# A change to a kernel

A Trainium2 kernel in raw Bass. Each change is traced through the code before it is run; then its result is given, and at the end why.

## The inputs

From the reference program:

~~~python
kernel_name = 'mk_conv_attn_hybrid_d2_conv_nchw256_r4_436eb7'
~~~

The reference program's inputs, by name, type and shape:

~~~text
x: float32 [16, 64, 16, 16]
L0_conv_W1: float32 [64, 64]
L0_conv_b1: float32 [64]
L0_conv_Wl: float32 [9, 256, 128]
L0_conv_bl: float32 [9, 128]
L0_conv_Wr: float32 [9, 256, 128]
L0_conv_Wf: float32 [128, 256]
L0_conv_bf: float32 [256]
L0_conv_W2: float32 [64, 64]
L0_conv_b2: float32 [64]
L1_attn_W_in: float32 [64, 256]
L1_attn_b_in: float32 [256]
L1_attn_W_conv: float32 [128, 128]
L1_attn_b_conv: float32 [128]
L1_attn_A_log: float32 [128, 16]
L1_attn_W_bc: float32 [128, 32]
L1_attn_b_bc: float32 [32]
L1_attn_W_dt: float32 [128, 128]
L1_attn_b_dt: float32 [128]
L1_attn_W_out: float32 [128, 64]
L1_attn_b_out: float32 [64]
L1_ffn_Wr: float32 [64, 8]
L1_ffn_br: float32 [8]
L1_ffn_ln_g: float32 [8, 64]
L1_ffn_ln_b: float32 [8, 64]
L1_ffn_W1: float32 [8, 64, 256]
L1_ffn_b1: float32 [8, 256]
L1_ffn_W2: float32 [8, 256, 64]
L1_ffn_b2: float32 [8, 64]
~~~

## The kernel

This version passes the check below. Parts that the changes do not touch are left out, as marked.

~~~python
import concourse.bass as bass
from concourse import mybir
from contextlib import ExitStack
B, D, HW = 16, 64, 256
HALF = B // 2
G = HALF
T = 2 * HW
HID, NODES, NE = 128, 64, 9
NODE = {"A": (0, 32), "B": (32, 48), "C": (48, 64)}
EDGES = [("A", "B"), ("B", "A"), ("A", "C"), ("C", "A"), ("B", "C"), ("C", "B"), ("A", "A"), ("B", "B"), ("C", "C")]
INNER, ST = 128, 16
BLK = INNER // ST
NBLK = INNER // BLK
SLOTS = NBLK // 2
CHUNKS = 4
BY_PE = (12, 13, 14, 15)
EXP_ORDER = (0, 1, 2, 3, 4, 5, 6, 7, 8, 9, 10, 12, 13, 11, 14, 15)
EXP, FH = 8, 256
KC = FH // 128
NROWS = EXP * KC + NE + 2 + 1 + 1 + 1 + EXP + 1 + EXP + EXP
EPS = 1e-5
R, _at = {}, 0
for _name, _n in (("b1", EXP * KC), ("bl", NE), ("b_in", 2), ("b_conv", 1), ("b_dt", 1),
                  ("b_out", 1), ("b2", EXP), ("cb2", 1), ("ln_g", EXP), ("ln_b", EXP)):
    R[_name] = _at
    _at += _n
assert _at == NROWS
SEMS = """ld_x0 ld_x1 ld_rows ld_wgn ld_wr ld_wl ld_wf ld_wssm ld_ffn ld_dup
pdt pu k_sel0 b0
gn_stat gn_agg gn_avg gn_dev gn_dsq gn_var gn_ln gn_rs gn_out
k_zero k_ident k_sel k_misc k_selu k_seld k_selw k_mask k_cw1 bbx bbcol
ht_mm ht_ev mu_ready wrs_ready o_mm c_mm bls_ready c_ev r_add r_ready out_mm out_ev y_mm res_ready
prep1 cols_ev wmt_ev a_exp a_neg a_selx prep2 wz bz b1c wbr ffn_g ffn_h ffn_l
cen1 sq1 var1 ln1 rs1 xn1 z_mm g_mm xc sg
dtz_mm b_mm c_rep_mm sp_abs sp_exp sp_ln sp_relu cs dt u dt_out u_out dt_in0 dt_in1 dt_in2 dt_pe u_in0 u_in1 u_in2 u_in3 col0 aexp
bm scan cm ysum
yg po t1 cen2 sq2 var2 ln2 rs2 lnq rq tn xn2 xh2 xl2
lg lgb m1 dd ex s1 ms1 o1 e2 m2 s2 s2r ms2 o2 den rden num wt wn vhi vlo wtr wtc wb_mm wb
f1 gl f2 me acc out_sem""".split()
def rep(ap, axis, n):
    v = ap.unsqueeze(axis)
    return v.broadcast_to([*v.shape[:axis], n, *v.shape[axis + 1:]])
def build(nc, x, cW1, cb1, Wl, bl, Wr, Wf, bf, cW2, cb2, W_in, b_in, W_conv, b_conv, A_log, W_bc, b_bc,
          W_dt, b_dt, W_out, b_out, fWr, fbr, ln_g, ln_b, W1, b1, W2, b2, out):
    fp32, f32r = mybir.dt.float32, mybir.dt.float32r
    ALU = mybir.AluOpType
    ACT = mybir.ActivationFunctionType
    AX = mybir.AxisListType.X
    dt_dram = nc.dram_tensor("dt_scratch", (2, BLK, NBLK, T), fp32, kind="Internal").ap()
    u_dram = nc.dram_tensor("u_scratch", (2, BLK, NBLK, T), fp32, kind="Internal").ap()
    ctx = ExitStack()
    with ctx:
        def sb(name, shape, dt=fp32):
            return ctx.enter_context(nc.sbuf_tensor(name, shape, dt))
        S = {n: ctx.enter_context(nc.semaphore(n)) for n in SEMS}
        def since(eng, name, count):
            if count <= 0:
                return
            eng.wait_ge(S[name], count)
        def so_far(g, ahead):
            return min(g + ahead, G)
# ... lines 62 to 88 left out
        bbcol = sb("bbcol", [128, 2])
# ... lines 90 to 109 left out
        xnt = sb("xnt", [128, HW])
        xc = sb("xc", [128, 2, T])
        sg = sb("sg", [128, 3, T])
        sp = sb("sp", [128, T])
        rl = sb("rl", [128, T])
        u = rl
        dts = sb("dts", [128, 2, T])
        Cs = sb("Cs", [128, 2, T])
        av = sb("av", [128, NBLK, T])
        ub = sb("ub", [128, NBLK, T])
        RING = 8
        hs = sb("hs", [128, RING, 2, T])
        ygs = sb("ygs", [128, T])
        t1 = sb("t1s", [128, 2, HW])
        sq2 = sb("sq2s", [128, HW])
        rs2 = sb("rs2s", [128, HW])
        rqs = sb("rqs", [128, HW])
        tns = sb("tns", [128, HW])
        xnt2 = sb("xnt2", [64, T])
        X2 = sb("X2", [128, T], f32r)
        rt = sb("rt", [128, 12, 4, EXP])
        rv = sb("rv", [128, 8, 4])
        vv = sb("vv", [128, 2, 2, 2, EXP])
        wT = sb("wT", [32, HW], f32r)
        wbs = sb("wbs", [128, EXP, HW])
        hb = sb("hb", [128, 4, T])
        mes = sb("mes", [128, 4, HW])
        acc = sb("accs", [128, 2, HW])
        def within(buf, at, shape):
            n = 1
            for d in shape:
                n *= d
            names = "abcd"[:len(shape)]
            view = buf[:, at:at + n]
            if len(shape) > 1:
                view = view.rearrange("p (" + " ".join(names) + ") -> p " + " ".join(names), **dict(zip(names[1:], shape[1:])))
            return view, at + n
        gn = hs[:, :, :, :].rearrange("p a b t -> p (a b t)")[:, 0:HALF * HW].rearrange("p (b f) -> p b f", b=HALF)
        buf0 = av[:, :, :].rearrange("p m t -> p (m t)")
        buf1 = ub[:, :, :].rearrange("p m t -> p (m t)")
        sel0 = hs[:, RING - 1, :, :].rearrange("p a t -> p (a t)")[:, 0:4 * 128].rearrange("p (m n) -> p m n", m=4)
        B0 = hs[:, RING - 2, 0, :]
        W1g = wbs[:, :, :]
        W1r = hb[:, :, :].rearrange("p r t -> p (r t)").rearrange("p (e f) -> p e f", e=EXP)
        Wrs_raw, at = within(buf0, 0, [NE, 2, HID])
        Wls, at = within(buf0, at, [NE, 2, HID])
        hT, at = within(buf0, at, [2, B, NODES])
        Wrsum, at = within(buf1, 0, [3, 2, HID])
        rT, at = within(buf1, at, [B, NODES])
        selWf, at = within(buf1[0:32], at, [EXP, 2, 64])
        Wfs, at = within(buf1, at, [HW])
        bfs, at = within(buf1, at, [HW])
        Wcv, at = within(buf1, at, [INNER])
        Asel, at = within(buf1, at, [ST, BLK])
        cb1s, at = within(buf1, at, [NODES])
        cW1bd, at = within(buf1, at, [2 * NODES])
        rows, at = within(buf1[0:NROWS], at, [128])
        assert at <= NBLK * T
        P = ctx.enter_context(nc.psum_tensor("P", [128, 8, 512], fp32))
        BB = 2
        XD, XA, XB, XC, YS = 3, 4, 5, 6, 7
        v = nc.vector
        a_ = nc.scalar
        pe = nc.tensor
        gp = nc.gpsimd
        def node_edges(t):
            return [i for i, (_, d) in enumerate(EDGES) if d == t]
# ... lines 177 to 179 left out
        def step_out(eng, g, p):
            eng.wait_ge(S["dt"], g + 1)
            eng.dma_start(dt_dram[p].rearrange("e j t -> j e t"), dts[:, p, :]).then_inc(S["dt_out"], 16)
            eng.wait_ge(S["u"], g + 1)
            eng.dma_start(u_dram[p].rearrange("e j t -> j e t"), u[:, :]).then_inc(S["u_out"], 16)
        def loads(c, g):
            return 16 * (g if c == 0 else g + 1)
        def sp_spread(sp_, g, p):
# ... lines 188 to 193 left out
            for c in range(CHUNKS):
# ... lines 195 to 199 left out
                if 4 * c not in BY_PE:
                    sp_.dma_start(av[:, 4 * c:4 * c + 4, :], rep(dt_dram[p][:, 4 * c:4 * c + 4, :], 0, ST)).then_inc(S[f"dt_in{c}"], 16)
                if c == (g == 0):
                    sp_.wait_ge(S["u_out"], 16 * (g + 1))
                sp_.dma_start(ub[:, 4 * c:4 * c + 4, :], rep(u_dram[p][:, 4 * c:4 * c + 4, :], 0, ST)).then_inc(S[f"u_in{c}"], 16)
        def sp_out(sp_, g, p):
            sp_.wait_ge(S["acc"], EXP * (g + 1))
            for h in range(2):
                sp_.dma_start(ov[h, :, g:g + 1, :], acc[64 * h:64 * h + 64, p:p + 1, :]).then_inc(S["out_sem"], 16)
        @block.sync
        def _(sp_):
# ... lines 211 to 215 left out
            for h in range(2):
                sp_.dma_start(cW1bd[64 * h:64 * h + 64, NODES * h:NODES * h + NODES], cW1).then_inc(S["ld_wgn"], 16)
            sp_.dma_start(cb1s[:, :], rep(cb1, 0, 128)).then_inc(S["ld_wgn"], 16)
            for fh in range(2):
                sp_.dma_start(Wrs_raw[:, :, fh, :], Wr[:, 128 * fh:128 * fh + 128, :].rearrange("i f n -> f i n")).then_inc(S["ld_wr"], 16)
            for fh in range(2):
                sp_.dma_start(Wls[:, :, fh, :], Wl[:, 128 * fh:128 * fh + 128, :].rearrange("i f n -> f i n")).then_inc(S["ld_wl"], 16)
            sp_.dma_start(Wfs[:, :], Wf).then_inc(S["ld_wf"], 16)
            sp_.dma_start(bfs[:, :], rep(bf, 0, 128)).then_inc(S["ld_wf"], 16)
            def row(name, ap, off=0):
                sp_.dma_start(rows[R[name] + off:R[name] + off + ap.shape[0], 0:ap.shape[-1]], ap).then_inc(S["ld_rows"], 16)
# ... lines 227 to 244 left out
            for h in range(2):
                sp_.dma_start(Wrt[64 * h:64 * h + 64, h, :], fWr).then_inc(S["ld_dup"], 16)
            sp_.dma_start(brs[:, :], rep(fbr, 0, 128)).then_inc(S["ld_dup"], 16)
            for g in range(2):
                sp_spread(sp_, g, g % 2)
# ... lines 250 to 255 left out
        def step_input(eng, by, g, p):
            eng.wait_ge(S["sp_ln"], g + 1)
            eng.wait_ge(S["sp_relu"], g + 1)
            since(eng, "dt_out", 16 * (g - 1))
            since(eng, "dt_pe", len(BY_PE) * (g - 1))
            by.tensor_tensor(dts[:, p, :], rl[:, :], sp[:, :], ALU.add).then_inc(S["dt"], 1)
            eng.wait_ge(S["dt"], g + 1)
            by.tensor_tensor(u[:, :], dts[:, p, :], xc[:, p, :], ALU.mult).then_inc(S["u"], 1)
        def pool_restart(eng, g, c):
            if 4 * c not in BY_PE:
                since(eng, f"dt_in{c}", loads(c, g))
            gp.memset(av[:, 4 * c:4 * c + 4, :].rearrange("p m (h f) -> p m h f", h=2)[:, :, :, 0:1], 0.0).then_inc(S["col0"], 1)
        def pool_slot(eng, g, p, n):
            eng.wait_ge(S["scan"], SLOTS * g + n + 1)
            if n == 0:
                eng.wait_ge(S["cs"], g + 1)
            at = (SLOTS * g + n) % RING
            gp.tensor_tensor(hs[:, at, :, :], hs[:, at, :, :],
                             rep(Cs[:, p, :], 1, 2), ALU.mult).then_inc(S["cm"], 1)
        def pool_acc(eng, g, p, e):
            eng.wait_ge(S["me"], EXP * g + e + 1)
            if e == 0:
                since(eng, "out_sem", 32 * g)
                prev = t1[:, p, :]
            else:
                eng.wait_ge(S["acc"], EXP * g + e)
                prev = acc[:, p, :]
            gp.tensor_tensor(acc[:, p, :], prev, mes[:, e % 4, :], ALU.add).then_inc(S["acc"], 1)
        def pool_x2(eng, g):
            eng.wait_ge(S["xh2"], g + 1)
            eng.wait_ge(S["cm"], min(SLOTS * (g + 1) + 2, SLOTS * G))
            since(eng, "acc", EXP * g)
            gp.tensor_tensor(X2[64:128, :], xnt2[:, :], X2[0:64, :], ALU.subtract).then_inc(S["xl2"], 1)
        def pool_router(eng, g):
            eng.wait_ge(S["xl2"], g + 1)
            eng.wait_ge(S["o2"], g + 1)
            gp.tensor_tensor(rt[:, 9], rt[:, 8], rep(rv[:, 2], 2, EXP), ALU.mult).then_inc(S["num"], 1)
            eng.wait_ge(S["num"], g + 1)
            gp.tensor_tensor(rt[:, 10], rt[:, 9], rt[:, 4], ALU.add).then_inc(S["wt"], 1)
            eng.wait_ge(S["wt"], g + 1)
            eng.wait_ge(S["rden"], g + 1)
            gp.tensor_tensor(rt[:, 11], rt[:, 10], rep(rv[:, 5], 2, EXP), ALU.mult).then_inc(S["wn"], 1)
            eng.wait_ge(S["wn"], g + 1)
            w4 = rt[:, 11].rearrange("p (q h) e -> p q h e", h=2)
            since(eng, "wtr", 2 * g)
            gp.tensor_copy(vv[:, :, :, 0, :].bitcast(f32r), w4).then_inc(S["vhi"], 1)
            eng.wait_ge(S["vhi"], g + 1)
            gp.tensor_tensor(vv[:, :, :, 1, :], w4, vv[:, :, :, 0, :], ALU.subtract).then_inc(S["vlo"], 1)
        @block.gpsimd
        def _(eng):
# ... lines 306 to 343 left out
            for k, m in enumerate(BY_PE):
                gp.tensor_copy(selD[:, k, :].rearrange("p (s e) -> p s e", e=BLK),
                               rep(ident[:, BLK * m:BLK * m + BLK], 1, ST)).then_inc(S["k_seld"], 1)
            for m in range(4):
                gp.tensor_copy(sel0[:, m, :].rearrange("p (s e) -> p s e", e=BLK),
                               rep(ident[:, BLK * m:BLK * m + BLK], 1, ST)).then_inc(S["k_sel0"], 1)
            eng.wait_ge(S["ld_wr"], 32)
            for ti, t in enumerate("ABC"):
                e0, e1, e2 = node_edges(t)
                gp.tensor_tensor(Wrsum[:, ti], Wrs_raw[:, e0], Wrs_raw[:, e1], ALU.add).then_inc(S["wrs_ready"], 1)
            eng.wait_ge(S["wrs_ready"], 3)
            for ti, t in enumerate("ABC"):
                gp.tensor_tensor(Wrsum[:, ti], Wrsum[:, ti], Wrs_raw[:, node_edges(t)[2]], ALU.add).then_inc(S["wrs_ready"], 1)
            eng.wait_ge(S["ld_ffn"], 32)
            eng.wait_ge(S["cols_ev"], 1)
            gp.tensor_tensor(W1g[:, :, :], W1r[:, :, :], rep(cols[:, R["ln_g"]:R["ln_g"] + EXP], 2, FH),
                             ALU.mult).then_inc(S["ffn_g"], 1)
            eng.wait_ge(S["ffn_h"], 1)
            gp.tensor_tensor(W1L[:, :, :], W1g[:, :, :], W1H[:, :, :], ALU.subtract).then_inc(S["ffn_l"], 1)
# ... lines 363 to 365 left out
            def body(i, p, nxt, nxt2, prev):
                q = 1 - p
                def weighted(lo):
                    if prev is not None:
                        for e in range(lo, lo + 2):
                            pool_acc(eng, prev, q, e)
                pool_slot(eng, i, p, 0)
                if i == 0:
                    pool_restart(eng, 0, 1)
                if nxt is not None:
                    step_input(eng, gp, nxt, q)
                if i > 0:
                    pool_restart(eng, i, 2)
                pool_slot(eng, i, p, 1)
                if prev is not None:
                    pool_x2(eng, prev)
                    pool_router(eng, prev)
                pool_slot(eng, i, p, 2)
                if i == 0:
                    pool_restart(eng, 0, 2)
                pool_slot(eng, i, p, 3)
                pool_slot(eng, i, p, 4)
                weighted(0)
                pool_slot(eng, i, p, 5)
                weighted(2)
                pool_slot(eng, i, p, 6)
                if nxt is not None and i > 0:
                    pool_restart(eng, nxt, 0)
                    pool_restart(eng, nxt, 1)
                weighted(4)
                pool_slot(eng, i, p, 7)
                if nxt is not None and i == 0:
                    pool_restart(eng, nxt, 0)
                    pool_restart(eng, nxt, 1)
                weighted(6)
# ... lines 401 to 406 left out
        def act_lnA1(eng, g, bank=XD):
            eng.wait_ge(S["cen1"], g + 1)
            since(eng, "var1", g)
            a_.activation(sq[:, :], P[:, bank, 0:HW], ACT.Square).then_inc(S["sq1"], 1)
        def act_lnA2(eng, g, bank=XD):
            eng.wait_ge(S["var1"], g + 1)
            since(eng, "xn1", g)
            a_.activation(rs[:, :], P[:, bank, HW:T], ACT.Ln, bias=epst[:, 0:1]).then_inc(S["ln1"], 1)
            eng.wait_ge(S["ln1"], g + 1)
            a_.activation(rs[:, :], rs[:, :], ACT.Exp, scale=-0.5).then_inc(S["rs1"], 1)
        def act_siluz(eng, g):
            eng.wait_ge(S["z_mm"], g + 1)
            since(eng, "c_rep_mm", g - 1)
            since(eng, "b_mm", g - 1)
            since(eng, "u", g - 1)
            a_.activation(xc[:, g % 2, :], P[:, XA, :], ACT.Silu, bias=bz[:, 0:1]).then_inc(S["xc"], 1)
        def act_silug(eng, g):
            eng.wait_ge(S["g_mm"], g + 1)
            since(eng, "yg", g - 2)
            a_.activation(sg[:, g % 3, :], P[:, XC, :], ACT.Silu, bias=cols[:, R["b_in"] + 1:R["b_in"] + 2]).then_inc(S["sg"], 1)
        def act_abs(eng, g):
            eng.wait_ge(S["dtz_mm"], g + 1)
            since(eng, "dt", g)
            a_.activation(sp[:, :], P[:, XA, :], ACT.Abs, bias=cols[:, R["b_dt"]:R["b_dt"] + 1]).then_inc(S["sp_abs"], 1)
        def act_softplus(eng, g):
            eng.wait_ge(S["sp_abs"], g + 1)
            a_.activation(sp[:, :], sp[:, :], ACT.Exp, scale=-1.0).then_inc(S["sp_exp"], 1)
            eng.wait_ge(S["sp_exp"], g + 1)
            a_.activation(sp[:, :], sp[:, :], ACT.Ln, bias=onet[:, 0:1]).then_inc(S["sp_ln"], 1)
        def act_c(eng, g, p):
            eng.wait_ge(S["c_rep_mm"], g + 1)
            since(eng, "cm", SLOTS * (g - 1))
            a_.activation(Cs[:, p, :], P[:, XC, :], ACT.Identity, bias=bbcol[:, 1:2]).then_inc(S["cs"], 1)
        def act_decay(eng, g, *blocks):
            for m in blocks:
                steps = av[:, m, :].rearrange("p (h f) -> p h f", h=2)[:, :, 1:HW]
                if m in BY_PE:
                    eng.wait_ge(S["dt_pe"], len(BY_PE) * g + BY_PE.index(m) + 1)
                    since(eng, "scan", SLOTS * (g - 1) + m // 2 + 1)
                    dt_of = P[:, (YS, XA)[m % 2], :].rearrange("p (h f) -> p h f", h=2)[:, :, 1:HW]
                elif g == 0 and m < 4:
                    eng.wait_ge(S["pdt"], m + 1)
                    dt_of = P[:, (YS, XB)[m % 2], :].rearrange("p (h f) -> p h f", h=2)[:, :, 1:HW]
                else:
                    if m % 4 == 0:
                        eng.wait_ge(S[f"dt_in{m // 4}"], loads(m // 4, g))
                    dt_of = steps
                a_.activation(steps, dt_of, ACT.Exp, scale=Aneg[:, m:m + 1]).then_inc(S["aexp"], 1)
        def act_lnF1(eng, g):
            eng.wait_ge(S["cen2"], g + 1)
            since(eng, "var2", g)
            a_.activation(sq2[:, :], P[:, XB, 0:HW], ACT.Square).then_inc(S["sq2"], 1)
        def act_lnF2(eng, g):
            eng.wait_ge(S["var2"], g + 1)
            since(eng, "tn", g)
            a_.activation(rs2[:, :], P[:, XB, HW:T], ACT.Ln, bias=epst[:, 0:1]).then_inc(S["ln2"], 1)
            since(eng, "xn2", 2 * g)
            a_.activation(rqs[:, :], P[:, XB, HW:T], ACT.Ln, scale=1.0 + EPS, bias=eps2t[:, 0:1]).then_inc(S["lnq"], 1)
            eng.wait_ge(S["ln2"], g + 1)
            a_.activation(rs2[:, :], rs2[:, :], ACT.Exp, scale=-0.5).then_inc(S["rs2"], 1)
            eng.wait_ge(S["lnq"], g + 1)
            a_.activation(rqs[:, :], rqs[:, :], ACT.Exp, scale=-0.5).then_inc(S["rq"], 1)
        def act_router(eng, g):
            eng.wait_ge(S["dd"], g + 1)
            a_.activation(rt[:, 2], rt[:, 1], ACT.Exp).then_inc(S["ex"], 1)
        def act_wt(eng, g):
            eng.wait_ge(S["wtr"], 2 * (g + 1))
            since(eng, "wb_mm", EXP * g)
            a_.activation(wT[:, :], P[0:32, XD, 0:HW], ACT.Copy).then_inc(S["wtc"], 1)
        def act_wb(eng, g, r):
            eng.wait_ge(S["wb_mm"], EXP * g + 2 * r + 2)
            if r == 0:
                since(eng, "me", EXP * g)
            a_.activation(wbs[:, 2 * r:2 * r + 2, :].rearrange("p e f -> p (e f)"), P[:, YS, :], ACT.Copy).then_inc(S["wb"], 1)
        def act_gelu(eng, g, p):
            for r in (2 * p, 2 * p + 1):
                eng.wait_ge(S["f1"], EXP * KC * g + r + 1)
                since(eng, "f2", EXP * KC * g + max(r - 3, 0))
                a_.activation(hb[:, r % 4, :], P[:, (XA, XB)[r % 2], :], ACT.Gelu, bias=b1c[:, r:r + 1]).then_inc(S["gl"], 1)
        @block.scalar
        def _(eng):
            for ap, src, sem in ((Wcv[:, :], W_conv, "ld_wssm"), (Als[:, :], A_log, "ld_wssm"), (Wins[0:64, :], W_in, "ld_wssm"),
                                 (Wins[64:128, :], W_in, "ld_wssm"), (Wbcs[:, :], W_bc, "ld_wssm"), (Wdts[:, :], W_dt, "ld_wssm"),
                                 *((Wouts[32 * q:32 * q + 32, :], W_out.rearrange("(c q e) n -> q c e n", c=4, q=4)[q], "ld_wssm") for q in range(4))):
                eng.dma_start(ap, src).then_inc(S[sem], 16)
            a_.preload_act_table_set("natural_log_exp_and_others")
            eng.wait_ge(S["k_misc"], 4)
            eng.wait_ge(S["gn_var"], 1)
            a_.activation(gvar[:, :], P[:, 0, 2 * HALF:3 * HALF], ACT.Ln, bias=epst[:, 0:1]).then_inc(S["gn_ln"], 1)
            eng.wait_ge(S["gn_ln"], 1)
            a_.activation(grs[:, :], gvar[:, :], ACT.Exp, scale=-0.5).then_inc(S["gn_rs"], 1)
            eng.wait_ge(S["prep1"], 4)
            eng.wait_ge(S["wmt_ev"], 2)
            a_.activation(Aexp[:, :], P[:, 7, 192:192 + NBLK], ACT.Exp).then_inc(S["a_exp"], 1)
            eng.wait_ge(S["ffn_g"], 1)
            a_.activation(W1H[:, :, :], W1g[:, :, :], ACT.Copy).then_inc(S["ffn_h"], 1)
            eng.wait_ge(S["r_add"], 3)
            for b in (0, HALF // 2):
                part = rT[:, :, :].rearrange("p (h b) n -> p h b n", h=2)[:, :, b:b + HALF // 2, :]
                a_.activation(part, part, ACT.Relu, scale=1.0 / 3.0).then_inc(S["r_ready"], 1)
            def body(i, p, nxt, nxt2, prev):
                q = 1 - p
                act_decay(eng, i, 4, 5, 6, 7)
                if i == 0:
                    step_out(eng, 1, 1)
                act_decay(eng, i, 8, 9)
                if prev is not None:
                    act_lnF1(eng, prev)
                act_decay(eng, i, 10)
                if prev is not None:
                    act_lnF2(eng, prev)
                if nxt is not None:
                    act_c(eng, nxt, q)
                act_decay(eng, i, 12)
                if nxt2 is not None:
                    act_lnA1(eng, nxt2)
                act_decay(eng, i, 13, 11)
                if nxt2 is not None:
                    act_lnA2(eng, nxt2)
                if prev is not None:
                    act_router(eng, prev)
                act_decay(eng, i, 14, 15)
                if prev is not None:
                    a_.preload_act_table_set("gelu_and_others")
                    for n in range(EXP):
                        act_gelu(eng, prev, n)
                        if n == 0:
                            act_wt(eng, prev)
                        if n in range(1, 5):
                            act_wb(eng, prev, n - 1)
                if nxt2 is not None:
                    a_.preload_act_table_set("silu_and_others")
                    act_siluz(eng, nxt2)
                    act_silug(eng, nxt2)
                a_.preload_act_table_set("natural_log_exp_and_others")
                if nxt is not None:
                    act_decay(eng, nxt, 0, 1)
                if nxt2 is not None:
                    act_abs(eng, nxt2)
                    act_softplus(eng, nxt2)
                if nxt is not None:
                    act_decay(eng, nxt, 2, 3)
            act_lnA1(eng, 0, XA)
            act_lnA2(eng, 0, XA)
            a_.preload_act_table_set("silu_and_others")
            act_siluz(eng, 0)
            act_silug(eng, 0)
            a_.preload_act_table_set("natural_log_exp_and_others")
            act_abs(eng, 0)
            act_softplus(eng, 0)
            act_c(eng, 0, 0)
            eng.wait_ge(S["b_mm"], 1)
            a_.activation(B0, P[:, BB, :], ACT.Identity, bias=bbcol[:, 0:1]).then_inc(S["b0"], 1)
            act_lnA1(eng, 1)
            eng.wait_ge(S["res_ready"], 4)
            act_decay(eng, 0, 0, 1)
            act_lnA2(eng, 1)
            act_decay(eng, 0, 2, 3)
            a_.preload_act_table_set("silu_and_others")
            act_siluz(eng, 1)
            act_silug(eng, 1)
            a_.preload_act_table_set("natural_log_exp_and_others")
            act_abs(eng, 1)
            act_softplus(eng, 1)
            for i in range(G):
                body(i, i % 2, i + 1 if i + 1 < G else None, i + 2 if i + 2 < G else None, i - 1 if i > 0 else None)
            act_lnF1(eng, G - 1)
            act_lnF2(eng, G - 1)
            act_router(eng, G - 1)
            a_.preload_act_table_set("gelu_and_others")
            for n in range(EXP):
                act_gelu(eng, G - 1, n)
                if n == 0:
                    act_wt(eng, G - 1)
                if n in range(1, 5):
                    act_wb(eng, G - 1, n - 1)
        ring = P[:, 0:2, :]
        def dve_slot(eng, g, n):
            c = n // 2
            if n == 0:
                eng.wait_ge(S["b_mm"], g + 1)
            if g == 0 and n < 2:
                eng.wait_ge(S["pu"], 2 * n + 2)
                eng.wait_ge(S["b0"], 1)
                v.tensor_tensor(ring, ring, rep(B0, 1, 2), ALU.mult).then_inc(S["bm"], 1)
            else:
                if n % 2 == 0:
                    eng.wait_ge(S[f"u_in{c}"], loads(c, g))
                since(eng, "scan", SLOTS * g + n)
                v.scalar_tensor_tensor(out=ring, in0=rep(P[:, BB, :], 1, 2), scalar=bbcol[:, 0:1], in1=ub[:, 2 * n:2 * n + 2, :],
                                       op0=ALU.add, op1=ALU.mult).then_inc(S["bm"], 1)
            eng.wait_ge(S["bm"], SLOTS * g + n + 1)
            eng.wait_ge(S["aexp"], NBLK * g + max(EXP_ORDER.index(2 * n), EXP_ORDER.index(2 * n + 1)) + 1)
            if n % 2 == 0:
                eng.wait_ge(S["col0"], 1 if 2 * n in BY_PE else (CHUNKS - 1) * g + c + 2)
            since(eng, "ysum", 4 * g + n // 2 + 1 - RING // 2)
            v.tensor_tensor_scan(hs[:, (SLOTS * g + n) % RING].rearrange("p a t -> p (a t)"), av[:, 2 * n:2 * n + 2, :].rearrange("p a t -> p (a t)"),
                                 ring.rearrange("p a t -> p (a t)"), 0.0, ALU.mult, ALU.add).then_inc(S["scan"], 1)
        def dve_xn(eng, g, bank=XD):
            eng.wait_ge(S["rs1"], g + 1)
            since(eng, "g_mm", g)
            v.tensor_tensor(xnt[:, :], P[:, bank, 0:HW], rs[:, :], ALU.mult).then_inc(S["xn1"], 1)
        def dve_relu(eng, g):
            bdt = cols[:, R["b_dt"]:R["b_dt"] + 1]
            eng.wait_ge(S["sp_abs"], g + 1)
            since(eng, "u_out", 16 * g)
            if g == 1:
                eng.wait_ge(S["pu"], 4)
            v.tensor_scalar(rl[:, :], P[:, XA, :], bdt, 0.0, ALU.add, ALU.max).then_inc(S["sp_relu"], 1)
        def dve_gate(eng, g):
            eng.wait_ge(S["ysum"], 4 * (g + 1))
            eng.wait_ge(S["sg"], g + 1)
            since(eng, "po", g)
            v.tensor_tensor(ygs[:, :], P[:, YS, :], sg[:, g % 3, :], ALU.mult).then_inc(S["yg"], 1)
        def dve_t1(eng, g, p):
            eng.wait_ge(S["po"], g + 1)
            v.scalar_tensor_tensor(out=t1[:, p, :], in0=P[:, XC, 0:HW], scalar=cols[:, R["b_out"]:R["b_out"] + 1],
                                   in1=res[:, slice(g * HW, g * HW + HW)], op0=ALU.add, op1=ALU.add).then_inc(S["t1"], 1)
        def dve_lnF(eng, g):
            eng.wait_ge(S["rs2"], g + 1)
            since(eng, "lg", 2 * g)
            v.tensor_tensor(tns[:, :], P[:, XB, 0:HW], rs2[:, :], ALU.mult).then_inc(S["tn"], 1)
        def dve_xn2(eng, g):
            eng.wait_ge(S["rq"], g + 1)
            since(eng, "xl2", g)
            for h in range(2):
                q = slice(64 * h, 64 * h + 64)
                v.tensor_tensor(xnt2[:, HW * h:HW * h + HW], P[q, XB, 0:HW], rqs[q, :], ALU.mult).then_inc(S["xn2"], 1)
            eng.wait_ge(S["xn2"], 2 * (g + 1))
            since(eng, "f1", EXP * KC * g)
            v.tensor_copy(X2[0:64, :], xnt2[:, :]).then_inc(S["xh2"], 1)
        def dve_router1(eng, g):
            eng.wait_ge(S["lg"], 2 * (g + 1))
            v.tensor_tensor(rt[:, 0], P[:, XC, 0:4 * EXP].rearrange("p (c e) -> p c e", e=EXP),
                            rep(brs[:, :], 1, 4), ALU.add).then_inc(S["lgb"], 1)
            eng.wait_ge(S["lgb"], g + 1)
            v.tensor_reduce(rv[:, 0], rt[:, 0], AX, ALU.max).then_inc(S["m1"], 1)
            eng.wait_ge(S["m1"], g + 1)
            since(eng, "ex", g)
            v.tensor_tensor(rt[:, 1], rt[:, 0], rep(rv[:, 0], 2, EXP), ALU.subtract).then_inc(S["dd"], 1)
        def dve_router2(eng, g):
            bc = lambda k: rep(rv[:, k], 2, EXP)
            eng.wait_ge(S["ex"], g + 1)
            since(eng, "wn", g)
            v.scalar_tensor_tensor(out=rt[:, 3], in0=rt[:, 2], scalar=1.0, in1=rank[:, :, :], op0=ALU.is_ge, op1=ALU.mult).then_inc(S["s1"], 1)
            eng.wait_ge(S["s1"], g + 1)
            v.tensor_reduce(rv[:, 1], rt[:, 3], AX, ALU.max).then_inc(S["ms1"], 1)
            eng.wait_ge(S["ms1"], g + 1)
            v.tensor_tensor(rt[:, 4], rt[:, 3], bc(1), ALU.is_equal).then_inc(S["o1"], 1)
            eng.wait_ge(S["o1"], g + 1)
            v.scalar_tensor_tensor(out=rt[:, 5], in0=rt[:, 4], scalar=-2.0, in1=rt[:, 2], op0=ALU.mult, op1=ALU.add).then_inc(S["e2"], 1)
            eng.wait_ge(S["e2"], g + 1)
            v.tensor_reduce(rv[:, 2], rt[:, 5], AX, ALU.max).then_inc(S["m2"], 1)
            eng.wait_ge(S["m2"], g + 1)
            v.tensor_tensor(rt[:, 6], rt[:, 5], bc(2), ALU.is_equal).then_inc(S["s2"], 1)
            v.tensor_scalar(rv[:, 4], rv[:, 2], 1.0, None, ALU.add).then_inc(S["den"], 1)
            eng.wait_ge(S["s2"], g + 1)
            v.tensor_tensor(rt[:, 7], rt[:, 6], rank[:, :, :], ALU.mult).then_inc(S["s2r"], 1)
            eng.wait_ge(S["den"], g + 1)
            v.reciprocal(rv[:, 5], rv[:, 4]).then_inc(S["rden"], 1)
# ... lines 667 to 670 left out
        def dve_expert(eng, g, e):
            if e % 2 == 0:
                eng.wait_ge(S["f2"], EXP * KC * g + 2 * KC * (e // 2 + 1))
                eng.wait_ge(S["wb"], EXP // 2 * g + e // 2 + 1)
            since(eng, "acc", EXP * g + max(e - 3, 0))
            v.scalar_tensor_tensor(out=mes[:, e % 4, :], in0=P[:, (XC, XD)[e // 2 % 2], HW * (e % 2):HW * (e % 2) + HW],
                                   scalar=cols[:, R["b2"] + e:R["b2"] + e + 1], in1=wbs[:, e, :],
                                   op0=ALU.add, op1=ALU.mult).then_inc(S["me"], 1)
        @block.vector
        def _(eng):
# ... lines 681 to 693 left out
            eng.wait_ge(S["gn_dev"], 2)
            v.tensor_tensor(gdev[:, 0, :], gdev[:, 0, :], gdev[:, 0, :], ALU.mult).then_inc(S["gn_dsq"], 1)
            eng.wait_ge(S["gn_dsq"], 1)
            v.tensor_tensor(gdev[:, 1, :], gdev[:, 0, :], mv[:, :, 1], ALU.add).then_inc(S["gn_dsq"], 1)
            eng.wait_ge(S["gn_rs"], 1)
            for b in range(HALF):
                v.tensor_scalar(gn[:, b, :], rv3[:, b, :], gmean[:, b:b + 1], grs[:, b:b + 1], ALU.subtract, ALU.mult).then_inc(S["gn_out"], 1)
            eng.wait_ge(S["k_ident"], 1)
            v.tensor_reduce(mask8[:, :], ident[:, :].rearrange("p (j e) -> p e j", e=BLK), AX, ALU.add).then_inc(S["k_mask"], 1)
            eng.wait_ge(S["ld_wssm"], 160)
            eng.wait_ge(S["k_mask"], 1)
            v.tensor_tensor(Asel[:, :, :], rep(Als[:, :], 2, BLK), rep(mask8[:, :], 1, ST), ALU.mult).then_inc(S["a_selx"], 1)
            def features(fh):
                for c in range(2):
                    eng.wait_ge(S["ht_mm"], 2 * fh + c + 1)
                    v.tensor_tensor(hT[:, fh].rearrange("p (h b) n -> p b h n", h=2)[:, 4 * c:4 * c + 4],
                                    P[:, 2 * fh + c, :].rearrange("p (b h n) -> p b h n", h=2, n=NODES),
                                    rep(rep(cb1s[:, :], 1, 2), 1, 4), ALU.add).then_inc(S["ht_ev"], 1)
            eng.wait_ge(S["ld_wgn"], 48)
            features(0)
            features(1)
            eng.wait_ge(S["ld_rows"], 17 * 16)
            v.tensor_copy(bbx[:, :, :], rep(bbc[:, :], 2, BLK)).then_inc(S["bbx"], 1)
            eng.wait_ge(S["ht_ev"], 4)
            for ti, t in enumerate("ABC"):
                lo, hi = NODE[t]
                for fh in range(2):
                    v.tensor_reduce(mu[:, ti, fh, :], hT[:, fh, :, lo:hi], AX, ALU.add).then_inc(S["mu_ready"], 1)
            eng.wait_ge(S["mu_ready"], 6)
            for ti, t in enumerate("ABC"):
                lo, hi = NODE[t]
                v.tensor_scalar(mu[:, ti], mu[:, ti], 1.0 / (hi - lo), None, ALU.mult).then_inc(S["mu_ready"], 1)
            eng.wait_ge(S["prep1"], 4)
            v.tensor_copy(bbcol[:, :], P[:, 7, 208:210]).then_inc(S["bbcol"], 1)
# ... lines 728 to 756 left out
            for ti, t in enumerate("ABC"):
# ... lines 758 to 760 left out
                v.tensor_tensor(rT[:, :, lo:hi], P[:, bank, at:at + B * n].rearrange("p (b n) -> p b n", n=n),
                                rep(cT[:, ti, :], 2, n), ALU.add).then_inc(S["r_add"], 1)
            eng.wait_ge(S["k_zero"], 8)
            for k in range(4):
# ... lines 765 to 769 left out
            def outputs(c):
                eng.wait_ge(S["out_mm"], c + 1)
                v.tensor_tensor(gn[:, 2 * c:2 * c + 2, :], P[:, c, :].rearrange("p (b f) -> p b f", f=HW),
                                rep(bfs[:, :], 1, 2), ALU.add).then_inc(S["out_ev"], 1)
            def residual(c):
                eng.wait_ge(S["y_mm"], c + 1)
                v.scalar_tensor_tensor(out=res[:, 512 * c:512 * c + 512], in0=P[:, 4 + c, :], scalar=cols[:, R["cb2"]:R["cb2"] + 1],
                                       in1=res[:, 512 * c:512 * c + 512], op0=ALU.add, op1=ALU.add).then_inc(S["res_ready"], 1)
            outputs(0)
            outputs(1)
# ... lines 780 to 784 left out
            residual(3)
            def body(i, p, nxt, nxt2, prev):
                q = 1 - p
                def experts(lo):
                    if prev is not None:
                        dve_expert(eng, prev, lo)
                        dve_expert(eng, prev, lo + 1)
                dve_slot(eng, i, 0)
                if i == 0:
                    dve_xn(eng, 1)
                elif nxt is not None:
                    dve_relu(eng, nxt)
                if prev is not None:
                    dve_gate(eng, prev)
                    dve_t1(eng, prev, q)
                dve_slot(eng, i, 1)
                if i == 0:
                    dve_relu(eng, 1)
                if prev is not None:
                    dve_lnF(eng, prev)
                    dve_xn2(eng, prev)
                    dve_router1(eng, prev)
                if i > 0 and nxt2 is not None:
                    dve_xn(eng, nxt2)
                if prev is not None:
                    dve_router2(eng, prev)
                dve_slot(eng, i, 2)
                if i == 0:
                    eng.wait_ge(S["prep2"], 3)
                    v.tensor_tensor(b1c[:, :], P[:, XB, 0:EXP * KC], cols[:, R["b1"]:R["b1"] + EXP * KC], ALU.add).then_inc(S["b1c"], 1)
                dve_slot(eng, i, 3)
                if i == 0:
                    dve_xn(eng, 2)
                dve_slot(eng, i, 4)
                experts(0)
                dve_slot(eng, i, 5)
                experts(2)
                dve_slot(eng, i, 6)
                experts(4)
                dve_slot(eng, i, 7)
                experts(6)
# ... lines 826 to 838 left out
        def pe_sum(eng, g, k):
            eng.wait_ge(S["cm"], SLOTS * g + 2 * k + 2)
            if k == 0:
                since(eng, "yg", g)
                eng.wait_ge(S["aexp"], NBLK * g + EXP_ORDER.index(14) + 1)
                since(eng, "wb", EXP // 2 * min(g, G - 1))
            for q in range(4):
                n = 2 * k + q // 2
                last = pe.matmul(P[32 * q:32 * q + 32, YS, :], selS[:, k, :], hs[:, (SLOTS * g + n) % RING, q % 2, :],
                                 start=(k == 0), stop=(k == 3))
            last.then_inc(S["ysum"], 1)
        def pe_cenA(eng, g, bank=XD):
            since(eng, "me", EXP * (g - 3))
            pe.matmul(P[:, bank, 0:HW], cen_m[:, :], res[:, slice(g * HW, g * HW + HW)], start=True, stop=True).then_inc(S["cen1"], 1)
        def pe_varA(eng, g, bank=XD):
            eng.wait_ge(S["sq1"], g + 1)
            pe.matmul(P[:, bank, HW:T], avg_m[:, :], sq[:, :], start=True, stop=True).then_inc(S["var1"], 1)
        def pe_projz(eng, g):
            eng.wait_ge(S["xn1"], g + 1)
            since(eng, "sp_relu", g)
            since(eng, "aexp", NBLK * (g - 1))
            since(eng, "gl", EXP * KC * (g - 2) - 1)
            for h in range(2):
                last = pe.matmul(P[:, XA, HW * h:HW * h + HW], Wzs[:, h, :], xnt[:, :], start=True, stop=True)
            last.then_inc(S["z_mm"], 1)
        def pe_projg(eng, g):
            since(eng, "cs", g)
            since(eng, "me", EXP * (g - 2) - 2)
            for h in range(2):
                last = pe.matmul(P[:, XC, HW * h:HW * h + HW], Wgs[:, h, :], xnt[:, :], start=True, stop=True)
            last.then_inc(S["g_mm"], 1)
        def pe_dtz(eng, g):
            eng.wait_ge(S["xc"], g + 1)
            pe.matmul(P[:, XA, :], Wdts[:, :], xc[:, g % 2, :], start=True, stop=True).then_inc(S["dtz_mm"], 1)
        def pe_b(eng, g):
            eng.wait_ge(S["xc"], g + 1)
            since(eng, "bm", SLOTS * g)
            pe.matmul(P[:, BB, :], Wrep[:, 0].rearrange("p s e -> p (s e)"), xc[:, g % 2, :], start=True, stop=True).then_inc(S["b_mm"], 1)
        def pe_c(eng, g):
            eng.wait_ge(S["sg"], g + 1)
            since(eng, "t1", g - 1)
            pe.matmul(P[:, XC, :], Wrep[:, 1].rearrange("p s e -> p (s e)"), xc[:, g % 2, :], start=True, stop=True).then_inc(S["c_rep_mm"], 1)
        def pe_po(eng, g):
            eng.wait_ge(S["yg"], g + 1)
            since(eng, "me", EXP * g)
            eng.wait_ge(S["sg"], so_far(g, 3))
            for h in range(2):
                last = pe.matmul(P[64 * h:64 * h + 64, XC, 0:HW], Wouts[:, :], ygs[:, HW * h:HW * h + HW], start=True, stop=True)
            last.then_inc(S["po"], 1)
        def pe_cenF(eng, g, p):
            eng.wait_ge(S["t1"], g + 1)
            since(eng, "gl", EXP * KC * g)
            pe.matmul(P[:, XB, 0:HW], cen_m[:, :], t1[:, p, :], start=True, stop=True).then_inc(S["cen2"], 1)
        def pe_varF(eng, g):
            eng.wait_ge(S["sq2"], g + 1)
            pe.matmul(P[:, XB, HW:T], avg_m[:, :], sq2[:, :], start=True, stop=True).then_inc(S["var2"], 1)
        def pe_spread(eng, g, m):
            eng.wait_ge(S["dt"], g + 1)
            if m == 12:
                since(eng, "yg", g)
            elif m == 13:
                eng.wait_ge(S["sp_relu"], so_far(g, 2))
            else:
                eng.wait_ge(S["aexp"], NBLK * g + EXP_ORDER.index(m - 2) + 1)
            pe.matmul(P[:, (YS, XA)[m % 2], :], selD[:, m - BY_PE[0], :], dts[:, g % 2, :],
                      start=True, stop=True).then_inc(S["dt_pe"], 1)
        def pe_dt0(eng, m):
            if m >= 2:
                eng.wait_ge(S["aexp"], m - 1)
            pe.matmul(P[:, (YS, XB)[m % 2], :], sel0[:, m, :], dts[:, 0, :], start=True, stop=True).then_inc(S["pdt"], 1)
        def pe_u0(eng, m):
            pe.matmul(P[:, m % 2, :], sel0[:, m, :], u[:, :], start=True, stop=True).then_inc(S["pu"], 1)
        def pe_router(eng, g):
            eng.wait_ge(S["tn"], g + 1)
            eng.wait_ge(S["cs"], so_far(g, 3))
            for q in range(2):
                pe.matmul(P[:, XC, 2 * EXP * q:2 * EXP * q + 2 * EXP], tns[:, 128 * q:128 * q + 128],
                          Wrt[:, :, :].rearrange("p h e -> p (h e)"), start=True, stop=True).then_inc(S["lg"], 1)
        def pe_wt(eng, g):
            eng.wait_ge(S["vlo"], g + 1)
            eng.wait_ge(S["xn1"], so_far(g, 4))
            since(eng, "me", EXP * g)
            for q in range(2):
                pe.transpose(P[0:32, XD, 128 * q:128 * q + 128], vv[:, q].rearrange("p h r e -> p (h r e)"), ident[:, :]).then_inc(S["wtr"], 1)
        def pe_wb(eng, g, r):
            if r == 0:
                eng.wait_ge(S["wtc"], g + 1)
            else:
                eng.wait_ge(S["wb"], EXP // 2 * g + r)
            for e in (2 * r, 2 * r + 1):
                pe.matmul(P[:, YS, HW * (e % 2):HW * (e % 2) + HW], selW[:, e, :], wT[:, :],
                          start=True, stop=True).then_inc(S["wb_mm"], 1)
        def pe_f1(eng, g, r):
            e, k = r // KC, r % KC
            if r == 0:
                eng.wait_ge(S["xl2"], g + 1)
                eng.wait_ge(S["sp_relu"], so_far(g, 2))
                eng.wait_ge(S["aexp"], NBLK * so_far(g, 2))
            if r >= 2:
                eng.wait_ge(S["gl"], EXP * KC * g + r - 1)
            bank = (XA, XB)[r % 2]
            pe.matmul(P[:, bank, :], W1H[:, e, 128 * k:128 * k + 128], X2[:, :], start=True, stop=False)
            pe.matmul(P[:, bank, :], W1L[:, e, 128 * k:128 * k + 128], X2[:, :], start=False, stop=True).then_inc(S["f1"], 1)
# ... lines 942 to 955 left out
        def pe_pair(eng, g, p):
            if p < EXP:
                pe_f1(eng, g, 2 * p)
                pe_f1(eng, g, 2 * p + 1)
            if p > 0:
                pe_f2(eng, g, 2 * p - 2)
                pe_f2(eng, g, 2 * p - 1)
        def pe_warm(eng, n, bank=YS):
            for _ in range(n):
                pe.matmul(P[:, bank, :], W1H[:, 0, 0:128], W1H[:, 0:2, :].rearrange("p e f -> p (e f)"), start=True, stop=True)
        @block.tensor
        def _(eng):
# ... lines 968 to 974 left out
            def features(fh):
                for b in range(HALF):
                    if fh == 0:
                        eng.wait_ge(S["gn_out"], b + 1)
                    last = pe.matmul(P[:, 2 * fh + b // 4, 128 * (b % 4):128 * (b % 4) + 128], gn[:, b, 128 * fh:128 * fh + 128],
                                     cW1bd[:, :], start=True, stop=True)
                    if b % 4 == 3:
                        last.then_inc(S["ht_mm"], 1)
# ... lines 983 to 1015 left out
            def outputs(c):
                eng.wait_ge(S["r_ready"], c // 2 + 1)
                for b in range(2 * c, 2 * c + 2):
                    for h in range(2):
                        last = pe.matmul(P[64 * h:64 * h + 64, c, HW * (b % 2):HW * (b % 2) + HW], rT[:, HALF * h + b, :], Wfs[:, :],
                                         start=True, stop=True)
                last.then_inc(S["out_mm"], 1)
            def mixed(c):
                eng.wait_ge(S["out_ev"], c + 1)
                pe.matmul(P[:, 4 + c, :], cW2bd[:, :], gn[:, 2 * c:2 * c + 2, :].rearrange("p b f -> p (b f)"), start=True, stop=True).then_inc(S["y_mm"], 1)
# ... lines 1026 to 1048 left out
            pe_c(eng, 0)
            eng.wait_ge(S["k_sel0"], 4)
            eng.wait_ge(S["dt"], 1)
            pe_dt0(eng, 0)
# ... lines 1053 to 1058 left out
            pe_dt0(eng, 3)
            eng.wait_ge(S["scan"], 1)
            pe_u0(eng, 2)
            pe_u0(eng, 3)
# ... lines 1063 to 1074 left out
            def body(i, p, nxt, nxt2, prev):
                q = 1 - p
                if prev is not None:
                    pe_po(eng, prev)
                pe_spread(eng, i, 12)
                if prev is not None:
                    pe_cenF(eng, prev, q)
                    eng.wait_ge(S["sp_relu"], so_far(i, 2))
                    pe_warm(eng, 2, XA)
                    pe_varF(eng, prev)
                if nxt is not None:
                    pe_c(eng, nxt)
                pe_spread(eng, i, 13)
                if nxt2 is not None:
                    pe_cenA(eng, nxt2)
                if prev is not None:
                    pe_router(eng, prev)
                pe_spread(eng, i, 14)
                if nxt2 is not None:
                    pe_varA(eng, nxt2)
                pe_spread(eng, i, 15)
                if prev is not None:
                    eng.wait_ge(S["xl2"], prev + 1)
                    pe_warm(eng, 4, XB)
                    pe_pair(eng, prev, 0)
                    pe_wt(eng, prev)
                    pe_warm(eng, 3)
                    for n in range(1, 5):
                        pe_pair(eng, prev, n)
                        pe_wb(eng, prev, n - 1)
                    for n in range(5, 8):
                        pe_pair(eng, prev, n)
                if nxt2 is not None:
                    pe_projz(eng, nxt2)
                    pe_projg(eng, nxt2)
                if prev is not None:
                    pe_pair(eng, prev, 8)
                if nxt is not None:
                    pe_b(eng, nxt)
                if nxt2 is not None:
                    pe_dtz(eng, nxt2)
                for k in range(4):
                    pe_sum(eng, i, k)
            for i in range(G):
                if i == 1:
                    eng.wait_ge(S["k_selw"], 1)
                    eng.wait_ge(S["ld_dup"], 64)
                    eng.wait_ge(S["ffn_l"], 1)
                    eng.wait_ge(S["b1c"], 1)
                body(i, i % 2, i + 1 if i + 1 < G else None, i + 2 if i + 2 < G else None, i - 1 if i > 0 else None)
            pe_po(eng, G - 1)
# ... lines 1126 to 1140 left out
_INS = [('x', 'x'), ('L0_conv_W1', 'cW1'), ('L0_conv_b1', 'cb1'), ('L0_conv_Wl', 'Wl'), ('L0_conv_bl', 'bl'),
# ... lines 1142 to 1147 left out
def kernel(**inputs):
# ... lines 1149 to 1154 left out
    for name, short in _INS:
        a = _np.ascontiguousarray(inputs[name])
        arrays[f"in_{name}"] = a
        args[short] = nc.dram_tensor(f"in_{name}", a.shape, _mybir.dt.from_np(a.dtype), kind="ExternalInput").ap()
    args["out"] = nc.dram_tensor("out_0", (B, D, 16, 16), _mybir.dt.float32, kind="ExternalOutput").ap()
# ... lines 1160 to 1163 left out
~~~

## The check

Each version is built for the chip and then run in the instruction-level simulator with its race detector on. The run must end, and the outputs must be finite and agree with the reference within bounds. A version can fail by a data race, a semaphore race, a deadlock, NaN or inf, wrong values, a read of memory that it has not written, or a refusal by the build. The simulator fills memory that was never written with NaN and refuses most reads of bytes that still belong to an earlier tile.

## Change 1, to the kernel above

~~~diff
--- before.py
+++ after.py
@@ -26,7 +26,7 @@
     _at += _n
 assert _at == NROWS
 SEMS = """ld_x0 ld_x1 ld_rows ld_wgn ld_wr ld_wl ld_wf ld_wssm ld_ffn ld_dup
-pdt pu k_sel0 b0
+pdt pu k_sel0 bs pbm
 gn_stat gn_agg gn_avg gn_dev gn_dsq gn_var gn_ln gn_rs gn_out
 k_zero k_ident k_sel k_misc k_selu k_seld k_selw k_mask k_cw1 bbx bbcol
 ht_mm ht_ev mu_ready wrs_ready o_mm c_mm bls_ready c_ev r_add r_ready out_mm out_ev y_mm res_ready
@@ -119,6 +119,8 @@
         ub = sb("ub", [128, NBLK, T])
         RING = 8
         hs = sb("hs", [128, RING, 2, T])
+        Bs = sb("Bs", [128, 2, T])
+        POOLED = 2
         ygs = sb("ygs", [128, T])
         t1 = sb("t1s", [128, 2, HW])
         sq2 = sb("sq2s", [128, HW])
@@ -148,7 +150,6 @@
         buf0 = av[:, :, :].rearrange("p m t -> p (m t)")
         buf1 = ub[:, :, :].rearrange("p m t -> p (m t)")
         sel0 = hs[:, RING - 1, :, :].rearrange("p a t -> p (a t)")[:, 0:4 * 128].rearrange("p (m n) -> p m n", m=4)
-        B0 = hs[:, RING - 2, 0, :]
         W1g = wbs[:, :, :]
         W1r = hb[:, :, :].rearrange("p r t -> p (r t)").rearrange("p (e f) -> p e f", e=EXP)
         Wrs_raw, at = within(buf0, 0, [NE, 2, HID])
@@ -281,6 +282,12 @@
                 eng.wait_ge(S["acc"], EXP * g + e)
                 prev = acc[:, p, :]
             gp.tensor_tensor(acc[:, p, :], prev, mes[:, e % 4, :], ALU.add).then_inc(S["acc"], 1)
+        def pool_product(eng, g, p):
+            n = POOLED
+            eng.wait_ge(S["bs"], g + 1)
+            eng.wait_ge(S[f"u_in{n // 2}"], 16 * (g + 1))
+            at = ub[:, 2 * n:2 * n + 2, :]
+            gp.tensor_tensor(at, at, rep(Bs[:, p, :], 1, 2), ALU.mult).then_inc(S["pbm"], 1)
         def pool_x2(eng, g):
             eng.wait_ge(S["xh2"], g + 1)
             eng.wait_ge(S["cm"], min(SLOTS * (g + 1) + 2, SLOTS * G))
@@ -379,6 +386,9 @@
                 pool_slot(eng, i, p, 1)
                 if prev is not None:
                     pool_x2(eng, prev)
+                    eng.wait_ge(S["xl2"], prev + 1)
+                pool_product(eng, i, p)
+                if prev is not None:
                     pool_router(eng, prev)
                 pool_slot(eng, i, p, 2)
                 if i == 0:
@@ -437,6 +447,10 @@
             eng.wait_ge(S["c_rep_mm"], g + 1)
             since(eng, "cm", SLOTS * (g - 1))
             a_.activation(Cs[:, p, :], P[:, XC, :], ACT.Identity, bias=bbcol[:, 1:2]).then_inc(S["cs"], 1)
+        def act_b(eng, g, p):
+            eng.wait_ge(S["b_mm"], g + 1)
+            since(eng, "scan", SLOTS * (g - 1))
+            a_.activation(Bs[:, p, :], P[:, BB, :], ACT.Identity, bias=bbcol[:, 0:1]).then_inc(S["bs"], 1)
         def act_decay(eng, g, *blocks):
             for m in blocks:
                 steps = av[:, m, :].rearrange("p (h f) -> p h f", h=2)[:, :, 1:HW]
@@ -526,10 +540,14 @@
                 if prev is not None:
                     act_router(eng, prev)
                 act_decay(eng, i, 14, 15)
+                if prev is None:
+                    act_b(eng, nxt, q)
                 if prev is not None:
                     a_.preload_act_table_set("gelu_and_others")
                     for n in range(EXP):
                         act_gelu(eng, prev, n)
+                        if n == 0 and nxt is not None:
+                            act_b(eng, nxt, q)
                         if n == 0:
                             act_wt(eng, prev)
                         if n in range(1, 5):
@@ -555,8 +573,7 @@
             act_abs(eng, 0)
             act_softplus(eng, 0)
             act_c(eng, 0, 0)
-            eng.wait_ge(S["b_mm"], 1)
-            a_.activation(B0, P[:, BB, :], ACT.Identity, bias=bbcol[:, 0:1]).then_inc(S["b0"], 1)
+            act_b(eng, 0, 0)
             act_lnA1(eng, 1)
             eng.wait_ge(S["res_ready"], 4)
             act_decay(eng, 0, 0, 1)
@@ -583,25 +600,27 @@
         ring = P[:, 0:2, :]
         def dve_slot(eng, g, n):
             c = n // 2
-            if n == 0:
-                eng.wait_ge(S["b_mm"], g + 1)
-            if g == 0 and n < 2:
-                eng.wait_ge(S["pu"], 2 * n + 2)
-                eng.wait_ge(S["b0"], 1)
-                v.tensor_tensor(ring, ring, rep(B0, 1, 2), ALU.mult).then_inc(S["bm"], 1)
+            if n == POOLED:
+                eng.wait_ge(S["pbm"], g + 1)
+                src = ub[:, 2 * n:2 * n + 2, :]
             else:
-                if n % 2 == 0:
+                src = ring
+                eng.wait_ge(S["bs"], g + 1)
+                if g == 0 and n < 2:
+                    eng.wait_ge(S["pu"], 2 * n + 2)
+                    u_of = ring
+                else:
                     eng.wait_ge(S[f"u_in{c}"], loads(c, g))
+                    u_of = ub[:, 2 * n:2 * n + 2, :]
                 since(eng, "scan", SLOTS * g + n)
-                v.scalar_tensor_tensor(out=ring, in0=rep(P[:, BB, :], 1, 2), scalar=bbcol[:, 0:1], in1=ub[:, 2 * n:2 * n + 2, :],
-                                       op0=ALU.add, op1=ALU.mult).then_inc(S["bm"], 1)
-            eng.wait_ge(S["bm"], SLOTS * g + n + 1)
+                v.tensor_tensor(ring, u_of, rep(Bs[:, g % 2, :], 1, 2), ALU.mult).then_inc(S["bm"], 1)
+                eng.wait_ge(S["bm"], (SLOTS - 1) * g + n + 1 - (n > POOLED))
             eng.wait_ge(S["aexp"], NBLK * g + max(EXP_ORDER.index(2 * n), EXP_ORDER.index(2 * n + 1)) + 1)
             if n % 2 == 0:
                 eng.wait_ge(S["col0"], 1 if 2 * n in BY_PE else (CHUNKS - 1) * g + c + 2)
             since(eng, "ysum", 4 * g + n // 2 + 1 - RING // 2)
             v.tensor_tensor_scan(hs[:, (SLOTS * g + n) % RING].rearrange("p a t -> p (a t)"), av[:, 2 * n:2 * n + 2, :].rearrange("p a t -> p (a t)"),
-                                 ring.rearrange("p a t -> p (a t)"), 0.0, ALU.mult, ALU.add).then_inc(S["scan"], 1)
+                                 src.rearrange("p a t -> p (a t)"), 0.0, ALU.mult, ALU.add).then_inc(S["scan"], 1)
         def dve_xn(eng, g, bank=XD):
             eng.wait_ge(S["rs1"], g + 1)
             since(eng, "g_mm", g)
@@ -872,7 +891,7 @@
             pe.matmul(P[:, XA, :], Wdts[:, :], xc[:, g % 2, :], start=True, stop=True).then_inc(S["dtz_mm"], 1)
         def pe_b(eng, g):
             eng.wait_ge(S["xc"], g + 1)
-            since(eng, "bm", SLOTS * g)
+            since(eng, "bs", g)
             pe.matmul(P[:, BB, :], Wrep[:, 0].rearrange("p s e -> p (s e)"), xc[:, g % 2, :], start=True, stop=True).then_inc(S["b_mm"], 1)
         def pe_c(eng, g):
             eng.wait_ge(S["sg"], g + 1)
@@ -1093,9 +1112,11 @@
                 if nxt2 is not None:
                     pe_varA(eng, nxt2)
                 pe_spread(eng, i, 15)
+                if nxt is not None:
+                    pe_b(eng, nxt)
                 if prev is not None:
                     eng.wait_ge(S["xl2"], prev + 1)
-                    pe_warm(eng, 4, XB)
+                    pe_warm(eng, 2, XB)
                     pe_pair(eng, prev, 0)
                     pe_wt(eng, prev)
                     pe_warm(eng, 3)
@@ -1109,8 +1130,6 @@
                     pe_projg(eng, nxt2)
                 if prev is not None:
                     pe_pair(eng, prev, 8)
-                if nxt is not None:
-                    pe_b(eng, nxt)
                 if nxt2 is not None:
                     pe_dtz(eng, nxt2)
                 for k in range(4):
~~~

### Trace

1. Hunks in order.
   - SEMS: `b0` leaves; `bs` and `pbm` arrive.
   - Allocations: `Bs` [128, 2, 512] fp32, 4096 bytes a partition; `POOLED = 2`; `B0`, a view of `hs` slot 6, goes.
   - `pool_product`: GpSimd multiplies `ub[:, 4:6, :]` in place by `Bs[:, p]`, increments `pbm`.
   - Pool body: an `xl2` wait and the product, between `pool_x2` and `pool_router`.
   - `act_b`: ScalarE reads bank BB (2), writes `Bs[:, p]`, increments `bs`; called in the prologue for 0, in body 0 after decay 14 and 15, later after the first gelu.
   - `dve_slot`: slot 2 scans `ub`; the other seven multiply into `ring` (banks 0 and 1); `bm` now counts 7 a step.
   - `pe_b`: waits `bs`, moves ahead of pair 0; warm count on XB goes 4 to 2.

2. Names and space. The printed users of `b0` are the prologue activation and `dve_slot`, and both are rewritten. The SEMS string now holds 144 names against the 256 on the core, of which some are reserved. The SBUF total cannot be formed because lines 62 to 88 and 90 to 109 are left out; growth is 4 KiB.

3. Do the `bm` counts agree? Step 0: n=0 waits 1, n=1 waits 2, n=2 makes none, n=3 waits 0+3+1-1 = 3, n=7 waits 7. Step 1: n=0 waits 7+1 = 8, n=3 waits 10. Step 7: n=7 waits 49+7 = 56, the final total. Each value names exactly the multiply just issued. The only other printed wait on `bm`, in `pe_b`, is replaced by `since(eng, "bs", g)`.

4. `sp_spread` is partly left out, so which semaphore frees `ub` and `av` for the next load is not visible. No claim about its unseen lines is made here. A wait on `scan` would cover the new use, since the slot-2 scan follows `pbm`.

5. Is `ub[:, 4:6]` loaded before the product? These rows belong to chunk 1, `ub[:, 4:8]`. `pool_product` waits `u_in1` at 16*(g+1): 16 at step 0, 64 at step 3, 128 at step 7. `loads(1, g)` gives the same values, and 16 is the full DMA count, which the Trainium skill's DMA page requires before the data is taken as landed. Slot 3 reads rows 6 and 7, disjoint from the product. The scan reads rows 4 and 5 only after `eng.wait_ge(S["pbm"], g + 1)`. Read after write is closed on both sides.

6. Is `Bs` written before each read and kept long enough? `bs` reaches 1 in the prologue, 2 in body 0, and i+2 in body i up to 8 in body 6; body 7 has `nxt` None. DVE and Pool wait `bs >= g+1`. For reuse, `act_b(g)` overwrites the half used by g-2 and waits `scan >= 8*(g-1)`: for g=2, scan 8, all of step 0. Every scan follows its own `bm`, or for slot 2 its `pbm`, so both readers are finished. For g=1 the count is 0, and `Bs[:, 1]` has no earlier user.

7. Bank BB. `pe_b(g)` overwrites it after `bs >= g`, which means the previous ScalarE read has completed; DVE no longer reads the bank. `act_b` reads after `b_mm >= g+1`. Bank 2 is therefore handed back and forth with no PE and ScalarE overlap. In step 0, `ring` multiplies by `Bs` in place after `pu` 2 and 4, and n=1 also waits `scan` 1, on which `pe_u0(2)` already depends.

8. Ring reuse when slot 2 skips it: n=3 writes `ring` after `since(eng, "scan", SLOTS * g + n)`, 8g+3, so scans 1 and 2 are done. At n=0 of step 1 the wait is 8. The ordering is kept although no multiply occurs at slot 2.

9. Can moving `pe_b` make a cycle? Body i: PE finishes `pe_spread(i, 15)`, which needs `aexp` 16i+13, then `pe_b(i+1)` needs `xc >= i+2`, made by `act_siluz(i+1)` in ScalarE's body i-1 (prologue when i=0), and `bs >= i+1`, made in body i-1 or the prologue. ScalarE's `act_b(i+1)` in body i comes after gelu 0, for which PE issues pair 0 after `pe_b`. Its `scan >= 8i` was already demanded by `act_decay(i, 15)`. In body 0 it needs only `pe_b(1)`, which waits for spread 15 and not for ScalarE's later work. No loop appears.

10. Can DVE slot 2 and Pool wait on each other? Slot 2 needs `pbm`. Pool first does slot 0, restarts, `step_input`, slot 1, and `pool_x2(prev)`. Those need scans 0 and 1, `sp_relu` from `dve_relu` after slot 0 (after slot 1 in step 0), and `xh2` from `dve_xn2`, all of which DVE issues before slot 2. In body 0 `step_input(1)` needs relu(1), issued ahead of slot 2 with `pu` 4. The `acc` wait in `pool_x2` is met by Pool's own earlier adds. `pool_router`, needing `o2`, stands after the product. `dve_router2` is partly left out; its printed `ex` wait is served by ScalarE `act_router`, whose earlier work in the body needs no slot-2 scan of step i. The order is acyclic.

11. Did removing `bm` from PE expose another write? After the old place come `pe_dtz`, guarded by `xc`, and `pe_sum`, guarded by `cm` and at k=0 by `yg`, `aexp`, `wb`. `pe_projz` has `sp_relu`, `aexp`, `gl`; `pe_projg` has `cs`, `me`. None leans on the lost wait. `act_siluz` keeps its `b_mm` and `c_rep_mm` waits for `xc` reuse. The two warm matmuls on XB still stand behind `xl2`.

12. Legality. GpSimd touches only SBUF. VectorE has at most one PSUM input, the step-0 `ring`; the others pair two SBUF inputs starting at partition 0, so quadrants agree. The slot-2 view `ub[:, 4:6]` flattens contiguously to 1024. `Identity` under the gelu set is a filler function; the Trainium skill's ScalarE page says such cheap functions sit in every set.

13. Values: (P + bias)*u, formerly fused, is now `Identity` plus multiply in fp32, the same sum and product.

14. Weighing: the riskiest new access is the in-place GpSimd write of `ub[:, 4:6]`, closed by `u_in1` before and `pbm` after. Remaining doubt lies in the unseen `sp_spread` waits and the SBUF total. No fault was found in printed code; the forecast is that the version passes.

Verdict before the run: it passes the check (chance of passing: 83 in 100).

### Result

The version passed the check. It also gave the right result on a Trainium2 chip.

## Why change 1 passed

A near version failed with a data race:

~~~text
PsumBankConflict: PSUM bank conflict (core 0): Activation READ(P) and the earlier DVE READ(P) both use PSUM bank 2, partitions 0-31, and nothing orders them: the earlier instruction is DVE instruction #105 and engine Activation is only synchronized with DVE instructions through #103.
[cut]
~~~

From that version to this one (the hunks that bear on the fault; 6 others are left out):

~~~diff
--- before.py
+++ after.py
@@ -120,5 +120,5 @@
         RING = 8
         hs = sb("hs", [128, RING, 2, T])
-        Bs = sb("Bs", [128, T])
+        Bs = sb("Bs", [128, 2, T])
         POOLED = 2
         ygs = sb("ygs", [128, T])
@@ -449,8 +448,8 @@
             since(eng, "cm", SLOTS * (g - 1))
             a_.activation(Cs[:, p, :], P[:, XC, :], ACT.Identity, bias=bbcol[:, 1:2]).then_inc(S["cs"], 1)
-        def act_b(eng, g):
+        def act_b(eng, g, p):
             eng.wait_ge(S["b_mm"], g + 1)
-            since(eng, "pbm", g)
-            a_.activation(Bs[:, :], P[:, BB, :], ACT.Identity, bias=bbcol[:, 0:1]).then_inc(S["bs"], 1)
+            since(eng, "scan", SLOTS * (g - 1))
+            a_.activation(Bs[:, p, :], P[:, BB, :], ACT.Identity, bias=bbcol[:, 0:1]).then_inc(S["bs"], 1)
         def act_decay(eng, g, *blocks):
             for m in blocks:
@@ -522,5 +521,4 @@
             def body(i, p, nxt, nxt2, prev):
                 q = 1 - p
-                act_b(eng, i)
                 act_decay(eng, i, 4, 5, 6, 7)
                 if i == 0:
@@ -543,8 +541,12 @@
                     act_router(eng, prev)
                 act_decay(eng, i, 14, 15)
+                if prev is None:
+                    act_b(eng, nxt, q)
                 if prev is not None:
                     a_.preload_act_table_set("gelu_and_others")
                     for n in range(EXP):
                         act_gelu(eng, prev, n)
+                        if n == 0 and nxt is not None:
+                            act_b(eng, nxt, q)
                         if n == 0:
                             act_wt(eng, prev)
@@ -572,6 +574,5 @@
             act_softplus(eng, 0)
             act_c(eng, 0, 0)
-            eng.wait_ge(S["b_mm"], 1)
-            a_.activation(B0, P[:, BB, :], ACT.Identity, bias=bbcol[:, 0:1]).then_inc(S["b0"], 1)
+            act_b(eng, 0, 0)
             act_lnA1(eng, 1)
             eng.wait_ge(S["res_ready"], 4)
@@ -598,10 +599,6 @@
                     act_wb(eng, G - 1, n - 1)
         ring = P[:, 0:2, :]
-        def products(g, n):
-            return (SLOTS - 1) * g + n - (n > POOLED)
         def dve_slot(eng, g, n):
             c = n // 2
-            if n == 0:
-                eng.wait_ge(S["b_mm"], g + 1)
             if n == POOLED:
                 eng.wait_ge(S["pbm"], g + 1)
@@ -609,14 +606,14 @@
             else:
                 src = ring
+                eng.wait_ge(S["bs"], g + 1)
                 if g == 0 and n < 2:
                     eng.wait_ge(S["pu"], 2 * n + 2)
-                    eng.wait_ge(S["b0"], 1)
-                    v.tensor_tensor(ring, ring, rep(B0, 1, 2), ALU.mult).then_inc(S["bm"], 1)
+                    u_of = ring
                 else:
                     eng.wait_ge(S[f"u_in{c}"], loads(c, g))
-                    since(eng, "scan", SLOTS * g + n)
-                    v.scalar_tensor_tensor(out=ring, in0=rep(P[:, BB, :], 1, 2), scalar=bbcol[:, 0:1], in1=ub[:, 2 * n:2 * n + 2, :],
-                                           op0=ALU.add, op1=ALU.mult).then_inc(S["bm"], 1)
-                eng.wait_ge(S["bm"], products(g, n + 1))
+                    u_of = ub[:, 2 * n:2 * n + 2, :]
+                since(eng, "scan", SLOTS * g + n)
+                v.tensor_tensor(ring, u_of, rep(Bs[:, g % 2, :], 1, 2), ALU.mult).then_inc(S["bm"], 1)
+                eng.wait_ge(S["bm"], (SLOTS - 1) * g + n + 1 - (n > POOLED))
             eng.wait_ge(S["aexp"], NBLK * g + max(EXP_ORDER.index(2 * n), EXP_ORDER.index(2 * n + 1)) + 1)
             if n % 2 == 0:
@@ -895,5 +892,4 @@
         def pe_b(eng, g):
             eng.wait_ge(S["xc"], g + 1)
-            since(eng, "bm", products(g, 0))
             since(eng, "bs", g)
             pe.matmul(P[:, BB, :], Wrep[:, 0].rearrange("p s e -> p (s e)"), xc[:, g % 2, :], start=True, stop=True).then_inc(S["b_mm"], 1)
~~~

The easiest break is PSUM bank 2 (`BB`), which holds the B projection. This version leaves it one reader: `act_b` copies it to `Bs[:, p, :]`, and every VectorE multiply in `dve_slot` takes `rep(Bs[:, g % 2, :], 1, 2)` after `eng.wait_ge(S["bs"], g + 1)`. `pe_b` rewrites the bank only after `since(eng, "bs", g)`; `act_b` reads it only after `b_mm >= g+1`.

The near version kept VectorE's `in0=rep(P[:, BB, :], 1, 2)` while `act_b(eng, i)` opened ScalarE's body and read the same bank. Those reads were held only by `b_mm` and `since(eng, "pbm", g)`, neither of which orders ScalarE behind VectorE's reads of the same step. The message names an Activation read against DVE instruction #105 in bank 2; the pair is likely `act_b` and one such slot multiply. The kernel before the change was safe: ScalarE read bank 2 once, and slots 0 and 1 of step 0 waited for `b0` before VectorE's first `BB` read at slot 2.

The deciding rule, that two engines may not use one bank and quadrant at once, reads included, comes from the PSUM skill page and agrees with the message. `Bs` in turn is safe because `since(eng, "scan", SLOTS * (g - 1))` frees a half only after its step's scans. The near version on a chip: not run.

The trace in hindsight. The forecast was right. Step 7 decided it: "DVE no longer reads the bank", so bank 2 passes only between TensorE and ScalarE; step 6 closed the reuse of `Bs`.

Step 12 is false in "the others pair two SBUF inputs": seven of the eight scans in each step still read `ring` in PSUM beside `av`, and only slot 2's scan has two SBUF inputs. One PSUM input per instruction remains legal.

Recounted and right: 144 semaphores; `bm` 7, 8, 10, 56; `u_in1` 16, 64, 128; `aexp` 16i+13; `scan` 8i.

Step 4 rested on the left-out part of `sp_spread`, step 10 partly on `dve_router2`, step 2 on an unformed space total. The checker pass and the right chip result settle these doubts for this run.

To carry over. When a PSUM operand gains a copy made by another engine, check that the old engine's direct reads of that bank are gone or ordered against the copying read, since two reads of one bank and quadrant also collide.
